# A change to a kernel

A Trainium2 kernel in raw Bass. Each change is traced through the code before it is run; then its result is given, and at the end why.

## The inputs

The reference program's inputs, by name, type and shape:

~~~text
x: float32 [16, 64, 256]
ctx_1024: float32 [16, 1601, 256]
mask_BxS2_bk0: bool [16, 1601]
L0_xattn_g1: float32 [256]
L0_xattn_b1: float32 [256]
L0_xattn_g2: float32 [256]
L0_xattn_b2: float32 [256]
L0_xattn_Wq: float32 [256, 1024]
L0_xattn_Wkv: float32 [256, 2048]
L0_xattn_Wout: float32 [1024, 256]
L0_attn_W_q: float32 [256, 256]
L0_attn_b_q: float32 [256]
L0_attn_W_k: float32 [256, 256]
L0_attn_b_k: float32 [256]
L0_attn_W_v: float32 [256, 256]
L0_attn_b_v: float32 [256]
L0_attn_W_o: float32 [256, 256]
L0_attn_b_o: float32 [256]
L0_ffn_w1: float32 [4, 256, 1024]
L0_ffn_b1: float32 [4, 1024]
L0_ffn_w2: float32 [4, 1024, 256]
L0_ffn_b2: float32 [4, 256]
L0_ffn_wr: float32 [256, 4]
L0_ffn_br: float32 [4]
~~~

## The kernel

This version passes the check below. Parts that the changes do not touch are left out, as marked.

~~~python
from contextlib import ExitStack
import numpy as np
import concourse.bass as bass
from concourse import mybir
ALU = mybir.AluOpType
ACT = mybir.ActivationFunctionType
AX = mybir.AxisListType
F32 = mybir.dt.float32
F32R = mybir.dt.float32r
BF16 = mybir.dt.bfloat16
U8 = mybir.dt.uint8
P = 128
B, L, D = 16, 64, 256
N = 1601
KD = D // P
HX, DX = 16, 64
PAIRS = HX // 2
INNER = HX * DX
E4, HID = 4, 1024
HT = HID // P
ROWS = B * L
RT = ROWS // P
CH = 13
KEYS = CH * P
LAST = N - 1
CPP = 12
TAIL = CPP * P
QTR = KEYS // 4
NEG = -3.0e38
EPS = 1e-5
GROUPS = [(0, 4), (4, 8), (8, 12), (12, 13)]
STAT = [*range(1, CH + 1), 0]
QK_RING = 4
WCOLS = {"wout": (0, PAIRS, D), "wqk": (2048, KD, 2 * D), "wvs": (3072, KD, D), "wos": (3584, KD, D)}
W1_AT, W2_AT = [4096 + 4096 * e for e in range(E4)], [6144 + 4096 * e for e in range(E4)]
WALL = 4096 + 4096 * E4
WPART = WALL // B
HRING = 16
# ... lines 39 to 44 stand in the diff
GELUS = (0, 8, 1, 2, 9, 3, 4, 10, 5, 6, 11, 7, 12, 13, 14, 15)
HL3 = ((0, 0), (0, 1), (1, 0))
X_UNITS = (0, 0, 0, 3, 4, 2, 0, 3, 0, 2, 0, 0, 0)
Y_UNITS = (0, 2, 2, 2, 2, 3, 0, 2, 0, 0, 0, 0, 0)
X_AT = {"W": 6, "P3": 10, "N0": 3, "N1": 7, "S4": 6, "S0": 10, "S1": 12}
Y_AT = {"P7": 9, "N2": 0, "N3": 0, "S2": 3, "S3": 3, "H": (3, 3, 5, 6, 8, 9, 10)}
H_CHUNKS = ((13, 0, 1), (2, 3), (4, 5), (6, 7), (8, 9), (10, 11), (12,))
def plan_x(has_a, has_b, has_next):
    ev = []
    units = [(i, j) for i in range(4) for j in range(4)]
    at = 2
    if has_a:
        ev += [("K", 0, 0), ("K", 1, 0), ("Q", 0), ("K", 0, 1), ("K", 1, 1)]
    for c in range(CH):
        if has_a:
            if c == 1:
                ev += unit_events(0, 0, 0)
            if c == 2:
                ev += [("K", 0, 2), ("K", 1, 2)] + unit_events(0, 1, 0)
            if c == 3:
                ev += [("K", 0, 3), ("K", 1, 3)]
            for i, j in units[at:at + X_UNITS[c]]:
                ev += unit_events(i, j, 0)
            at += X_UNITS[c]
            if c == X_AT["P3"] and has_b:
                ev += [("P", 3)]
# ... lines 71 to 110 left out
            ev += [("P", 7)]
    return ev + [("O", 0)]
def unit_events(i, j, first):
    ev = [("A", i, j)]
    if j == 0 and i < PAIRS - 1:
        ev += [("Q", i + 1)]
    if j == 1 and i > first:
        ev += [("P", i - 1)]
    if j == 3:
        ev += [("E", i)]
    return ev
def has_next(y):
    return ("S", 2) in y
def t_uses(ev):
    return [e for e in ev if e[0] == "T"]
K_BANK = ((0, 1), (2, 3), (2, 3), (3, 3))
X_FIRST, X_MID, X_END = plan_x(True, False, True), plan_x(True, True, True), plan_x(False, True, False)
X_LAST = plan_x(True, True, False)
Y_FIRST, Y_MID, Y_LAST = plan_y(False, True), plan_y(True, True), plan_y(True, False)
USE0 = {e: n for n, e in enumerate(t_uses(X_FIRST + Y_FIRST))}
USE = {e: n for n, e in enumerate(t_uses(X_MID + Y_MID))}
NUSE0, NUSE = len(USE0), len(USE)
USE_END = {e: n for n, e in enumerate(t_uses(X_END))}
assert NUSE % 2 == 0
def load_o(sp, to, o_scratch, n, arrived):
# ... lines 136 to 141 stand in the diff
        sp.dma_start(to[:, :, q, :].bitcast(F32), w_scratch[q].rearrange("p n c -> p (n c)")[:, at:at + k * width]
                     .rearrange("p (k n) -> p k n", k=k)).then_inc(arrived, 16)
class Batch:
    def __init__(self, off, turn=None):
        self.off, self.turn = off, turn
    def lin(self, k, c):
        n = self.off * k + c
        return n if self.turn is None else self.turn * k + n
    def use(self, e):
        if self.turn is None and self.off == 0:
            return USE0[e]
        return self.lin(NUSE, NUSE0 - NUSE + (USE_END if self.off == B else USE)[e])
    def bank(self, e):
        if self.turn is None and self.off == 0:
            return USE0[e] % 2
        return (NUSE0 + (USE_END if self.off == B else USE)[e]) % 2
    def least(self, k, c):
        return self.off * k + c
def wait(eng, sem, batch, k, c):
    assert batch.turn is None or batch.least(k, c) > 0
    if batch.least(k, c) > 0:
        eng.wait_ge(sem, batch.lin(k, c))
def apart(ins, sem):
    return ins.wait_op(sem, 1, "sem-ge")
def periods(eng, step):
# ... lines 167 to 179 left out
def split_pair(pe, out, weights, moving, first, last):
    for n, (a, b) in enumerate(HL3):
        mm = pe.matmul(out, weights(a), moving(b), start=first and n == 0, stop=last and n == 2)
    return mm
# ... lines 184 to 190 left out
class Context:
    def __init__(self, nc, ins, lat_scratch, qk_scratch, W, ctx):
        def sb(name, shape, dt):
            return ctx.enter_context(nc.sbuf_tensor(name, shape, dt))
        def sem(name):
            return ctx.enter_context(nc.semaphore(name))
        self.W, self.rows, self.mask = W, ins["ctx"], ins["mask"]
# ... lines 198 to 305 left out
def block_0(nc, ins, F, W, used, ctx):
    def sb(name, shape, dt):
        return ctx.enter_context(nc.sbuf_tensor(name, shape, dt))
    def sem(name):
        used.append(nc.alloc_semaphore(name))
        return used[-1]
# ... lines 312 to 325 left out
    q_bank = [ctx.enter_context(nc.psum_tensor(f"q_bank{n}", [P, 512], F32)) for n in range(2)]
    qk_bank = [ctx.enter_context(nc.psum_tensor(f"qk_bank{n}", [P, 512], F32)) for n in range(6)]
# ... lines 328 to 340 left out
    qk_full = sem("qk_full0")
# ... lines 342 to 348 left out
    split_of = [wq, wk, W["wv"]]
# ... lines 350 to 361 left out
    block = ctx.enter_context(nc.Block())
    @block.sync
    def _(sp):
# ... lines 365 to 369 left out
        F.load_centre(sp, first, 0)
        for g in range(3):
            F.load_rows(sp, first, 0, g)
        sp.dma_start(W["g1"][:, :], ins["g1"].partition_broadcast(P)).then_inc(g1_in, 16)
        sp.dma_start(W["b1"][:, :], ins["b1x"].partition_broadcast(P)).then_inc(g1_in, 16)
        sp.dma_start(F.mask8[:, :], F.mask[0, :].partition_broadcast(P)).then_inc(F.mask_in, 16)
        sp.wait_ge(lat_done, RT)
        sp.dma_start(F.lat_scratch.rearrange("(t b) l d -> (b l) t d", b=2), x[:, :, :]).then_inc(lat_out, 16)
        sp.wait_ge(wl_done, 1)
        sp.dma_start(raw_of[2], ins["wv"].rearrange("(k p) n -> p k n", p=P)).then_inc(w_in[2], 16)
        sp.wait_ge(lat_out, 16)
        F.load_rows(sp, first, 0, 3)
        for m in range(4 * PAIRS):
            n, k = m // 2, m % 2
            pair, half = n % PAIRS, n // PAIRS
            sp.wait_ge(qk_even, m + 1)
            sp.wait_ge(qk_odd, m + 1)
            at = (2 * pair + k) * 2
            sp.dma_start(F.qk_scratch[:, at:at + 2, 8 * half:8 * half + 8, :].rearrange("p h b l -> p h (b l)"),
                         qk_stage[m % QK_RING]).then_inc(F.qk_out[m % QK_RING], 16)
            if m == 2 * PAIRS + 2:
                for s in range(QK_RING):
                    sp.wait_ge(F.qk_out[s], 16 * (2 * PAIRS // QK_RING))
                F.load_q(sp, 0)
    @block.gpsimd
    def _(pool):
# ... lines 396 to 413 left out
        F.mask_bias(pool, first)
        pool.wait_ge(g1_in, 32)
        F.prepare(pool, first)
        pool.wait_ge(wh_done, 3)
        pool.tensor_tensor(W["wv"][:, :, 1, :], raw_of[2], W["wv"][:, :, 0, :].bitcast(F32), ALU.subtract).then_inc(wv_low, 1)
# ... lines 419 to 423 left out
    def _(dve):
# ... lines 425 to 448 left out
        def gemm(n):
            pair, half = n % PAIRS, n // PAIRS
            s = slice(half * 512, half * 512 + 512)
            dve.wait_ge(gemm_high, n + 1)
            dve.scalar_tensor_tensor(out=qT[:, 1, pair, s], in0=q_bank[n % 2][:, :], scalar=DX ** -0.5,
                                     in1=qT[:, 0, pair, s].bitcast(F32), op0=ALU.mult, op1=ALU.subtract
                                     ).then_inc(gemm_low, 1)
        def absorb(m):
            dve.wait_ge(qk_full, m + 1)
            if m >= QK_RING:
                dve.wait_ge(F.qk_out[m % QK_RING], 16 * (m // QK_RING))
            dve.tensor_copy(qk_stage[m % QK_RING][:, 1, :], qk_bank[2 * (m % 3) + 1][:, :]).then_inc(qk_odd, 1)
        def after(n):
            at = {0: (4, 0, 1), 1: (2,), 3: (3,)}
            for g in at.get(n, ()):
                F.moments(dve, first, g)
        tiles(gemm, absorb, after)
    @block.scalar
    def _(act):
# ... lines 468 to 477 left out
        def gemm(n):
            pair, half = n % PAIRS, n // PAIRS
            act.wait_ge(gemm_full, n + 1)
            act.activation(qT[:, 0, pair, half * 512:half * 512 + 512], q_bank[n % 2][:, :], ACT.Copy, scale=DX ** -0.5
                           ).then_inc(gemm_high, 1)
        def absorb(m):
            act.wait_ge(qk_full, m + 1)
            if m >= QK_RING:
                act.wait_ge(F.qk_out[m % QK_RING], 16 * (m // QK_RING))
            act.activation(qk_stage[m % QK_RING][:, 0, :], qk_bank[2 * (m % 3)][:, :], ACT.Copy).then_inc(qk_even, 1)
        def after(n):
            at = {3: (13, 0, 1), 4: (2, 3), 5: (4, 5), 6: (6, 7), 7: (8, 9), 8: (10, 11), 9: (12,)}
            if n in at:
                F.normalise(act, first, *at[n])
# ... lines 492 to 495 left out
    def _(pe):
# ... lines 497 to 502 left out
            mm.then_inc(lat_full, 1)
        pe.wait_ge(wl_done, 1)
        def gemm(n):
            pair, half = n % PAIRS, n // PAIRS
            s = slice(half * 512, half * 512 + 512)
            pe.wait_ge(lat_low, 2 + 2 * half)
            if n >= 2:
                pe.wait_ge(gemm_low, n - 1)
            for k in range(KD):
                mm = split_pair(pe, q_bank[n % 2][:, :], lambda q: wq[:, k, q, pair * P:(pair + 1) * P],
                                lambda q: latT[k][:, q, s], k == 0, k == KD - 1)
            mm.then_inc(gemm_full, 1)
        def absorb(m):
            n, k = m // 2, m % 2
            pair, half = n % PAIRS, n // PAIRS
            s = slice(half * 512, half * 512 + 512)
            pe.wait_ge(lat_low, 4)
            pe.wait_ge(wl_done, 2)
            pe.wait_ge(gemm_low, n + 1)
            if m >= 3:
                pe.wait_ge(qk_even, m - 2)
                pe.wait_ge(qk_odd, m - 2)
            for r, (a, b) in enumerate(HL3):
                for h in range(2):
                    rows = slice(h * L, h * L + L)
                    mm = pe.matmul(qk_bank[2 * (m % 3) + h][:, :], wk[rows, pair, a, k * P:(k + 1) * P],
# ... lines 529 to 540 stand in the diff
    qk32, q_high, q_done = F.qk32, F.q_high, F.q_done
    keys_done, mask_done, t_full, k_full = F.keys_done, F.mask_done, F.t_full, F.k_full
    keyT = W["keyT"]
    val = sb("val", [P, CH, 2, D], F32R)
    prob = sb("prob", [P, PAIRS, KEYS + 1], F32)
    probT = sb("probT", [P, 3, 2, 512], F32R)
    qkT = W["qkT"]
    outT = sb("outT", [P, KD, 2, 512], F32R)
    o_out, w_out = W["o_out"], W["w_out"]
    w_raw = W["w_raw"]
    w_split = W["w_split"]
    x0next = sb("x0next", [P, KD], F32)
    x0T = sb("x0T", [P, KD], F32)
    maxes = sb("maxes", [P, PAIRS, 5], F32)
# ... lines 555 to 563 stand in the diff
    x0_next = sem("x0_next")
    x0_done = sem("x0_done")
    val_high = sem("val_high")
    score_full = sem("score_full")
    max_done = sem("max_done")
    exp_done = sem("exp_done")
    rsum_done = sem("rsum_done")
    prob_done = sem("prob_done")
    pv_done = sem("pv_done")
    out_high = sem("out_high")
    out_done = [sem(f"out_done{h}") for h in range(2)]
    w_raw_in, w_high, w_low = sem("w_raw_in"), sem("w_high"), sem("w_low")
    nc.clear_and_free_semaphores(used)
    block = ctx.enter_context(nc.Block())
    @block.sync
    def _(sp):
        def load_q_mask(n, index):
            wait(sp, mask_done, n, 2, 0)
            wait(sp, q_done, n, 8, 0)
            if n.turn is None and n.off == 1:
                for s in range(QK_RING):
                    sp.wait_ge(F.qk_out[s], 16 * (4 * PAIRS // QK_RING))
            F.load_q(sp, index)
            sp.dma_start(F.mask8[:, :], F.mask[index, :].partition_broadcast(P)).then_inc(mask_in, 16)
        def store_o(b, h, index):
            wait(sp, out_done[h], b, 2, 0)
            sp.dma_start(o_scratch[h, :, index, :], outT[:, :, :, :].rearrange("p k q n -> p (k q n)").bitcast(F32)
# ... lines 591 to 594 left out
        def store_w(n, index):
            wait(sp, w_low, n, 1, 1)
            sp.dma_start(w_scratch[:, :, index, :].rearrange("q p c -> p q c"), w_split[:, :, :].bitcast(F32)).then_inc(w_out, 16)
        def step(b, x, y):
# ... lines 599 to 607 left out
            if b.off == B:
# ... lines 609 to 612 left out
                load_o(sp, W["o_home"], o_scratch, 0, W["o_in"][0])
                sp.wait_ge(q_done, 8 * B)
                load_o(sp, W["o_fore"], o_scratch, 1, W["o_in"][1])
                load_split(sp, W["wout"], w_scratch, WCOLS["wout"][0], W["self_in"][0])
                sp.wait_ge(val_done, 4 * B)
                sp.dma_start(W["stage"][:, 0:RT, :], ins["x"].rearrange("(t p) d -> p t d", p=P)).then_inc(W["x_in"], 16)
                load_split(sp, W["wqk"], w_scratch, WCOLS["wqk"][0], W["self_in"][1])
            if has_next(y):
                F.load_centre(sp, nxt, nxt.lin(1, 0))
# ... lines 622 to 624 left out
            if has_next(y):
                for g in range(4):
                    F.load_rows(sp, nxt, nxt.lin(1, 0), g)
# ... lines 628 to 635 left out
    def _(pool):
        def step(b, x, y):
            if ("Q", 0) in x and b.off > 0:
                F.mask_bias(pool, b)
# ... lines 640 to 643 left out
            if has_next(y):
                F.prepare(pool, Batch(b.off + 1, b.turn))
        periods(pool, step)
    @block.scalar
    def _(act):
        def half(b, events):
            for e in events:
                kind = e[0]
                if kind == "T":
                    act.wait_ge(t_full, b.use(e) + 1)
                    bank = t_bank[b.bank(e)]
# ... lines 655 to 669 left out
                if kind == "K":
                    k, g = e[1:]
                    a, z = GROUPS[g]
                    bank, at = s_bank[K_BANK[g][k]], 2 * P * k if g == 3 else 0
# ... lines 674 to 684 left out
                if kind == "O":
# ... lines 686 to 689 left out
                    for k in range(KD):
                        act.activation(outT[:, k, 0, :], o_bank[k][:, :], ACT.Identity, bias=x0T[:, k:k + 1]).then_inc(out_high, 1)
                if kind == "N":
# ... lines 693 to 695 left out
                    if b.turn is None and b.off == 0 and g == 0:
                        for s in range(QK_RING):
                            act.wait_ge(F.qk_out[s], 16 * (4 * PAIRS // QK_RING))
                    wait(act, pv_done, b, 26, z - 13)
                    act.activation(val[:, a:z, 0, :], raw[:, a:z, :], ACT.Copy).then_inc(val_high, 1)
                if kind == "H":
                    F.normalise(act, Batch(b.off + 1, b.turn), *e[1:])
        periods(act, lambda b, x, y: (half(b, x), half(b, y)))
    @block.vector
    def _(dve):
        def half(b, events):
            for e in events:
                kind = e[0]
                if kind == "T":
                    dve.wait_ge(t_high, b.use(e) + 1)
                    bank = t_bank[b.bank(e)]
# ... lines 712 to 720 left out
                if kind == "K":
                    k, g = e[1:]
                    a, z = GROUPS[g]
                    bank, at = s_bank[K_BANK[g][k]], 2 * P * k if g == 3 else 0
# ... lines 725 to 727 left out
                if kind == "A":
# ... lines 729 to 736 left out
                    apart(dve.tensor_tensor_reduce(out=prob[:, i, s], in0=s_bank[j][:, 0:QTR], in1=W["bias"][:, s],
                                                   scale=1.0, scalar=NEG, op0=ALU.add, op1=ALU.max,
                                                   accum_out=maxes[:, i, j:j + 1]), mask_done).then_inc(score_out, 1)
                    if j == 3:
                        wait(dve, score_out, b, 32, 4 * i + 4)
                        dve.tensor_reduce(negmax[:, i:i + 1], maxes[:, i, :], AX.X, ALU.max, negate=True
# ... lines 743 to 749 left out
                if kind == "O":
                    h = e[1]
                    for k in range(KD):
                        wait(dve, out_high, b, 4, 2 * h + k + 1 - 4 * h)
                        dve.scalar_tensor_tensor(out=outT[:, k, 1, :], in0=o_bank[k][:, :], scalar=x0T[:, k:k + 1],
# ... lines 755 to 767 left out
                if kind == "S":
                    F.moments(dve, n, e[1])
        periods(dve, lambda b, x, y: (half(b, x), half(b, y)))
    @block.tensor
    def _(pe):
        ident = W["ident"]
        def half(b, events):
            for e in events:
                kind = e[0]
                if kind == "T":
                    bank = t_bank[b.bank(e)]
# ... lines 779 to 788 left out
                if kind == "K":
                    k, g = e[1:]
                    a, z = GROUPS[g]
                    bank, at = s_bank[K_BANK[g][k]], 2 * P * k if g == 3 else 0
# ... lines 793 to 805 left out
                        mm.then_inc(k_full, 1)
                if kind == "A":
                    i, j = e[1:]
                    if j == 0:
                        wait(pe, q_done, b, 8, i + 1)
                    if i == 0:
                        wait(pe, k_done, b, 8, 2 * j + 2)
                    wait(pe, score_out, b, 32, 4 * i + j - 3)
                    for k in range(KD):
                        mm = split_pair(pe, s_bank[j][:, 0:QTR], lambda q: qkT[:, i % 2, k, q, :],
                                        lambda q: keyT[:, k, q, j * QTR:(j + 1) * QTR], k == 0, k == KD - 1)
                    mm.then_inc(score_full, 1)
                if kind == "V":
                    h, c = e[1:]
                    slot, _ = value_bank(h, c)
                    if h == 1 and c < 2:
                        pe.wait_ge(t_done, Batch(b.off - 1, b.turn).use(("T", 2, c)) + 1)
                    else:
                        pe.wait_ge(t_done, b.use(("T", h, c)) + 1)
                    if h == 0 and c % 4 == 0:
                        wait(pe, val_done, b, 4, c // 4 + 1)
                    for k in range(KD):
                        if c == 0:
                            wait(pe, out_done[1 - h], b, 2, k - 1)
                        mm = split_pair(pe, o_bank[k][:, :], lambda q: val[:, c, q, k * P:(k + 1) * P],
# ... lines 831 to 836 stand in the diff
    late = sb("late", [P, KD * 2 * KEYS], F32R)
    late_y = sb("late_y", [P, 4096], F32R)
    with ExitStack() as same:
        hid0 = same.enter_context(nc.sbuf_tensor("hid0", [P, HT, 512], F32))
    wv = sb("wv", [P, KD, 2, INNER], F32R)
    with ExitStack() as same:
        qk32, w_raw, g2, b2 = (same.enter_context(nc.sbuf_tensor(name, shape, F32)) for name, shape in (
            ("qk32", [P, PAIRS, KD, 2, L]), ("w_raw", [P, WPART]), ("g2", [P, D]), ("b2", [P, D])))
    fore = sb("fore", [P, 3072 + WPART], F32R)
    return {"keyT": late[:, :].rearrange("p (k q n) -> p k q n", k=KD, q=2),
            "wout": late[:, 0:4096].rearrange("p (k q n) -> p k q n", k=PAIRS, q=2),
            "hT": [t[:, 2048 * r:2048 * r + 2048].rearrange("p (q n) -> p q n", q=2) for t, n in ((late, 3), (late_y, 2), (fore, 2)) for r in range(n)],
            "lat0": late[:, 4096:6144].rearrange("p (q n) -> p q n", q=2),
            "wq": late[:, 0:4096].rearrange("p (k q n) -> p k q n", k=KD, q=2),
            "wk": late_y[:, 0:4096].rearrange("p (a q n) -> p a q n", a=PAIRS, q=2),
            "wqk": late[:, 4096:6144].rearrange("p (k q n) -> p k q n", k=KD, q=2),
            "w_split": late_y[:, 0:2 * WPART].rearrange("p (q n) -> p q n", q=2),
            "attT": late[:, 6144:6656].rearrange("p (k q n) -> p k q n", k=KD, q=2),
            "o_home": late_y[:, :].rearrange("p (b k q n) -> p b k q n", b=2, k=KD, q=2),
            "wv": wv, "hid0": hid0,
            "qk32": qk32, "w_raw": w_raw, "g2": g2, "b2": b2,
            "qkT": fore[:, 2048 + WPART:3072 + WPART].rearrange("p (z k q n) -> p z k q n", z=2, k=KD, q=2),
            "o_fore": fore[:, 0:4096].rearrange("p (b k q n) -> p b k q n", b=2, k=KD, q=2),
            "xnT": fore[:, 0:2048].rearrange("p (z q k n) -> p z q k n", z=2, q=2, k=KD),
            "wvs": fore[:, 2048:3072].rearrange("p (k q n) -> p k q n", k=KD, q=2),
            "wos": fore[:, 3072:4096].rearrange("p (k q n) -> p k q n", k=KD, q=2),
            "stage": sb("stage", [P, CH + 1, D], F32),
            "bqk": sb("bqk", [P, 2 * D], F32), "bv": sb("bv", [P, D], F32), "bo": sb("bo", [P, D], F32),
            "rot": sb("rot", [P, 2, 8], F32), "causal": sb("causal", [P, L], F32), "vmask": sb("vmask", [P, D], F32),
            "headmask": sb("headmask", [P, HM], F32),
            "o_in": [ctx.enter_context(nc.semaphore(f"o2_in{n}")) for n in range(ORING)],
            "c_in": ctx.enter_context(nc.semaphore("c2_in")),
            "x_in": ctx.enter_context(nc.semaphore("x2_in")),
            "o_out": [ctx.enter_context(nc.semaphore(f"o_out{h}")) for h in range(2)],
            "w_out": ctx.enter_context(nc.semaphore("w_out")),
            "self_in": [ctx.enter_context(nc.semaphore(f"self_in{n}")) for n in range(4)],
            "w1_in": ctx.enter_context(nc.semaphore("w1_in")),
# ... lines 874 to 879 stand in the diff
            "ident": ctx.enter_context(nc.sbuf_tensor("ident", [P, P], F32)),
            "neghalf": ctx.enter_context(nc.sbuf_tensor("neghalf", [P, 16], F32))}
def shared(nc, ctx):
    def sb(name, shape, dt):
        return ctx.enter_context(nc.sbuf_tensor(name, shape, dt))
    return {
        "g1": sb("g1", [P, D], F32),
        "b1": sb("b1", [P, D], F32),
        "bias": sb("bias", [P, KEYS + 1], BF16),
    }
def block_2(nc, ins, o_scratch, w_scratch, bank, x2, xn2T, E, W, ctx):
    def sb(name, shape, dt):
        return ctx.enter_context(nc.sbuf_tensor(name, shape, dt))
    def sem(name):
        return ctx.enter_context(nc.semaphore(name))
    H, DH = 16, D // 16
    x1 = x2
    ysplit = sb("ysplit", [P, 2, PAIRS, 2, L], F32R)
    xn = W["stage"][:, CH - 1:CH + 1, :]
    xnT = W["xnT"]
    wv, wo = W["wvs"], W["wos"]
    qk = sb("qk", [P, 2, 2 * D], F32)
    rc = sb("rc", [P, 2, 2 * D], F32)
    rs = sb("rs", [P, 2, 2 * D], F32)
    rqk = W["stage"][:, RT:RT + 4, :].rearrange("p (r c) d -> p r (c d)", r=2)
    vblk = sb("vblk", [P, 2, 2, D], F32)
    qT = sb("qT", [P, 2, 2, P], F32)
    kpar = sb("kpar", [P, 2, 2, 2, P], F32)
    sc = sb("sc", [P, 2, H, L], F32)
    mx = sb("mx", [P, 2, H], F32)
    sm = sb("sm", [P, 2, H], F32)
    rsm = sb("rsm", [P, 2, H], F32)
    pt = sb("pt", [P, 2, PAIRS, P], F32)
    att = sb("att", [P, 2, D], F32)
    attT = [sb("attT", [P, KD, 2, P], F32R), W["attT"]]
    xn2 = sb("xn2", [P, 2, D], F32)
    st = sb("st2", [P, 2, 2, 6], F32)
    mv = sb("mv2", [P, 2, 2, 2], F32)
    ve = sb("ve2", [P, 2, 2], F32)
    rstd = sb("rstd2", [P, 2, 2], F32)
    wout, wqk, xin = W["wout"], W["wqk"], W["stage"]
    units = [W["o_home"], E["w1"][:, :, :, :].rearrange("p k q n -> p (k q n)").rearrange("p (b k q n) -> p b k q n", b=2, k=KD, q=2),
             E["w2"][:, :, :, :].rearrange("p k q n -> p (k q n)").rearrange("p (b k q n) -> p b k q n", b=2, k=KD, q=2)]
# ... lines 923 to 932 stand in the diff
            for name, lag in (("d3n", 3), ("a2n", 0), ("a1", -1), ("b2", 1), ("y0", -2), ("d3", 3), ("a2", 0), ("c1", 1),
                              ("y1", -2), ("d1", 2), ("b1", 0), ("c1m", 1), ("b1v", 0), ("d2", 2), ("y2", -2), ("c2", 1),
                              ("y3", -2), ("e", 3), ("c3", 1)):
                if 0 <= s - lag < RT:
                    run(name, s - lag)
                if (s, name) in HIDDEN_AT:
                    run("f", HIDDEN_AT.index((s, name)))
    def unit(n):
        return W["o_fore"] if n == 1 else units[n % ORING]
    HIDDEN_AT = ((6, "d2"), (7, "b2"), (7, "d2"), (8, "b2"), (8, "d2"), (9, "d3"), (9, "d1"), (9, "d2"))
# ... lines 943 to 948 stand in the diff
    def doubled(ap):
        return ap.rearrange("p k (b u l) -> p (k b) u l", b=2, u=2)
    class Chain:
        def __init__(self, eng, sem_):
            self.eng, self.sem, self.n = eng, sem_, 0
        def __call__(self, ins):
            self.n += 1
            ins.then_inc(self.sem, 1)
            self.eng.wait_ge(self.sem, self.n)
    block = ctx.enter_context(nc.Block())
    @block.sync
    def _(sp):
        load_o(sp, units[2], o_scratch, 2, o_in[2])
        for n in range(ORING, 2 * RT):
            if n == 2 * RT - 2:
                for h in range(2):
                    sp.wait_ge(W["o_out"][h], 16 * B)
            if n == 4:
                sp.wait_ge(o_in[1], 16)
            else:
                sp.wait_ge(S["y_full"], 2 * (n - ORING) + 2)
            load_o(sp, units[n % ORING], o_scratch, n, o_in[n % ORING])
            if n == 4:
                sp.wait_ge(S["y_full"], 4)
                load_split(sp, wv, w_scratch, WCOLS["wvs"][0], w_in[2])
                load_split(sp, wo, w_scratch, WCOLS["wos"][0], w_in[3])
# ... lines 975 to 980 left out
        sp.wait_ge(S["y_full"], 2 * (2 * RT - 2))
        load_split(sp, E["w1"], w_scratch, W1_AT[0], W["w1_in"])
        sp.wait_ge(S["y_full"], 2 * (2 * RT - 1))
        load_split(sp, E["w2"], w_scratch, W2_AT[0], W["w2_in"])
    @block.scalar
    def _(act):
        def run(name, t):
            z = t % 2
            if name[0] == "y":
                piece = int(name[1])
                act.wait_ge(S["y_full"], 4 * t + piece + 1)
                if t >= 1:
                    act.wait_ge(S["x1_full"], t)
                for u in range(2):
                    rows = slice(u * L, u * L + L)
                    copy = act.activation(ysplit[rows, 0, 2 * piece:2 * piece + 2, :, :].rearrange("p a b l -> p (a b) l"),
                                          heads_of(bank[y_bank(t, piece)])[rows, :, u, :], ACT.Copy)
                copy.then_inc(S["y_high"], 1)
            if name == "a2":
                act.wait_ge(S["xnT_full"], t + 1)
                if t >= 2:
                    act.wait_ge(S["v_full"], t - 1)
                act.activation(doubled(xnT[:, z, 0, :, :]), twice(bank[0][:, D:2 * D]), ACT.Copy
                               ).then_inc(S["xnT_high"], 1)
# ... lines 1005 to 1042 left out
    def _(pool):
# ... lines 1044 to 1049 left out
        def run(name, t):
            z = t % 2
            if name == "a1":
                moments(0, z, t, "a_stat", "a_rstd")
# ... lines 1054 to 1057 left out
            if name == "b1":
                pool.wait_ge(S["qk_biased"], t + 1)
# ... lines 1060 to 1068 left out
                pool.wait_ge(S["v_masked"], t + 1)
                pool.tensor_tensor(vblk[:, z, :, :], vblk[:, z, :, :], bv[:, :].unsqueeze(1).to_broadcast([P, 2, D]), ALU.add
                                   ).then_inc(S["v_done"], 1)
                pool.wait_ge(S["xn_done"], t + 1)
# ... lines 1073 to 1077 left out
    def _(dve):
# ... lines 1079 to 1083 left out
        def run(name, t):
            z = t % 2
            if name[0] == "y":
                piece = int(name[1])
                dve.wait_ge(S["y_high"], 4 * t + piece + 1)
                for u in range(2):
                    rows = slice(u * L, u * L + L)
                    high, rest = (ysplit[rows, q, 2 * piece:2 * piece + 2, :, :].rearrange("p a b l -> p (a b) l") for q in range(2))
                    last = dve.tensor_tensor(rest, heads_of(bank[y_bank(t, piece)])[rows, :, u, :], high.bitcast(F32), ALU.subtract)
                last.then_inc(S["y_low"], 1)
            if name == "a1":
                dve.wait_ge(S["x1_full"], t + 1)
                dve.tensor_tensor(x1[:, t, :], bank[0][:, 0:D], xin[:, t, :], ALU.add).then_inc(S["x1_done"], 1)
                dve.wait_ge(S["x1_done"], t + 1)
                link(dve.bn_stats(st[:, 0, z, :], x1[:, t, :]))
                dve.bn_aggr(mv[:, 0, z, :], st[:, 0, z, :]).then_inc(S["a_stat"], 1)
            if name == "a2n":
                dve.wait_ge(S["a_rstd"], t + 1)
                if t >= 2:
                    dve.wait_ge(S["xnT_full"], t - 1)
                dve.tensor_scalar(xn[:, z, :], x1[:, t, :], mv[:, 0, z, 0:1], rstd[:, 0, z:z + 1], ALU.subtract, ALU.mult
                                  ).then_inc(S["xn_done"], 1)
            if name == "a2":
                dve.wait_ge(S["xnT_high"], t + 1)
                low(doubled(xnT[:, z, 1, :, :]), twice(bank[0][:, D:2 * D]), doubled(xnT[:, z, 0, :, :]), "xnT_low")
            if name == "b1":
                dve.wait_ge(S["qk_full"], t + 1)
                if t >= 2:
                    dve.wait_ge(S["rot_done"], 2 * t - 2)
                dve.tensor_tensor(qk[:, z, :], bank[2][:, :], bqk[:, :], ALU.add).then_inc(S["qk_biased"], 1)
            if name == "b1v":
                dve.wait_ge(S["v_full"], t + 1)
                if t >= 2:
                    dve.wait_ge(S["pv_full"], t - 1)
                dve.tensor_tensor(vblk[:, z, :, :], bank[3][:, :].rearrange("p (b d) -> p b d", b=2),
                                  vmask[:, :].unsqueeze(1).to_broadcast([P, 2, D]), ALU.mult).then_inc(S["v_masked"], 1)
# ... lines 1120 to 1126 left out
            if name == "c1m":
                dve.wait_ge(S["s_add"], 4 * t + 4)
                link(dve.tensor_reduce(mx[:, z, :], sc[:, z, :, :], AX.X, ALU.max))
                dve.tensor_tensor(sc[:, z, :, :], sc[:, z, :, :], mx[:, z, :].unsqueeze(2).to_broadcast([P, H, L]),
                                  ALU.subtract).then_inc(S["s_max"], 1)
            if name == "c2":
                dve.wait_ge(S["s_exp"], t + 1)
                link(dve.tensor_reduce(sm[:, z, :], sc[:, z, :, :], AX.X, ALU.add))
# ... lines 1135 to 1155 left out
                    dve.wait_ge(S["xn2T_full"], t - 1)
                dve.tensor_scalar(xn2[:, z, :], x2[:, t, :], mv[:, 1, z, 0:1], rstd[:, 1, z:z + 1], ALU.subtract, ALU.mult
                                  ).then_inc(S["xn2_done"], 1)
            if (name, t) == ("d3", 0):
                dve.wait_ge(S["wr_high"], 1)
                dve.tensor_tensor(E["wr"][:, :, 1, :], E["wrraw"][:, :, :], E["wr"][:, :, 0, :].bitcast(F32), ALU.subtract
                                  ).then_inc(S["wr_low"], 1)
            if name == "d3":
                dve.wait_ge(S["xn2T_high"], t + 1)
                low(xn2T[:, :, 1, t * P:(t + 1) * P], bank[7][:, 0:D].rearrange("p (k x) -> p k x", k=KD),
                    xn2T[:, :, 0, t * P:(t + 1) * P], "xn2T_low")
        stages(run)
    @block.tensor
    def _(pe):
        ident = W["ident"]
        def run(name, t):
            z = t % 2
            if name == "a1":
                pe.wait_ge(w_in[0], 32)
                pe.wait_ge(S["y_low"], 4 * t + 4)
                if t >= 1:
                    pe.wait_ge(S["x1_done"], t)
                if t >= 2:
                    pe.wait_ge(S["xnT_low"], t - 1)
                for a in range(PAIRS):
# ... lines 1181 to 1200 stand in the diff
                if t >= 1:
                    pe.wait_ge(S["xnT_low"], t)
                for k in range(KD):
                    mm = pe.transpose(bank[0][:, D + k * P:D + (k + 1) * P], xn[:, z, k * P:(k + 1) * P], ident[:, :])
                mm.then_inc(S["xnT_full"], 1)
            if name == "b1":
                pe.wait_ge(S["xnT_low"], t + 1)
                pe.wait_ge(w_in[1], 32)
                pe.wait_ge(w_in[2], 32)
                if t >= 1:
                    pe.wait_ge(S["qT_done"], 3 * t)
                for k in range(KD):
                    mm = split_pair(pe, bank[2][:, :], lambda q: xnT[:, z, q, k, L:L + P], lambda q: wqk[:, k, q, :],
                                    k == 0, k == KD - 1)
                mm.then_inc(S["qk_full"], 1)
                if t >= 1:
                    pe.wait_ge(S["v_masked"], t)
                    pe.wait_ge(S["s_add"], 4 * t)
                for b in range(2):
                    for k in range(KD):
                        mm = split_pair(pe, bank[3][:, b * D:(b + 1) * D],
                                        lambda q: xnT[:, z, q, k, b * P:(b + 1) * P],
                                        lambda q: wv[:, k, q, :], k == 0, k == KD - 1)
                mm.then_inc(S["v_full"], 1)
            if name == "b2":
                pe.wait_ge(S["rot_done"], 2 * t + 2)
                pe.wait_ge(S["qk_biased"], t + 1)
# ... lines 1228 to 1230 left out
            if name == "c1":
                pe.wait_ge(S["qT_done"], 3 * t + 3)
                pe.wait_ge(S["v_masked"], t + 1)
# ... lines 1234 to 1261 left out
            if name == "d1":
                pe.wait_ge(S["att_done"], t + 1)
                if t == 0:
                    pe.wait_ge(S["y_low"], 4 * TWO_BANKS)
# ... lines 1266 to 1270 left out
            if name == "d2":
                pe.wait_ge(S["attT_low"], t + 1)
                pe.wait_ge(w_in[3], 32)
                for k in range(KD):
                    mm = split_pair(pe, bank[7][:, 0:D], lambda q: attT[z][:, k, q, :], lambda q: wo[:, k, q, :],
# ... lines 1276 to 1282 left out
            if name == "e":
                pe.wait_ge(S["xn2T_low"], t + 1)
                pe.wait_ge(S["wr_low"], 1)
                for k in range(KD):
                    mm = split_pair(pe, bank[5][:, LOGITS_AT + E4 * t:LOGITS_AT + E4 * t + E4],
# ... lines 1288 to 1290 left out
            if name == "f":
                pe.wait_ge(W["w1_in"], 32)
                pe.wait_ge(S["xn2T_low"], RT // 2)
                if t == 0:
                    pe.wait_ge(S["y_low"], 4 * RT)
                else:
                    pe.wait_ge(W["h_raw"], t)
                for k in range(KD):
                    mm = split_pair(pe, bank[1][:, :], lambda q: E["w1"][:, k, q, t * P:(t + 1) * P],
# ... lines 1300 to 1302 left out
def block_3(nc, ins, out, w_scratch, gate_scratch, bank, x2, xn2T, E, W, ctx):
    def sb(name, shape, dt):
        return ctx.enter_context(nc.sbuf_tensor(name, shape, dt))
    def sem(name):
        return ctx.enter_context(nc.semaphore(name))
# ... lines 1308 to 1310 left out
    kept = W["stage"][:, :, :].rearrange("p c d -> p (c d)").rearrange("p (r n) -> p r n", r=7)
    hid = [t[:, r, :] for t, n in ((W["hid0"], HT), (kept, 7), (own, 1)) for r in range(n)]
# ... lines 1313 to 1345 left out
    y_full = sem("y_full")
# ... lines 1347 to 1355 left out
    block = ctx.enter_context(nc.Block())
    @block.sync
    def _(sp):
# ... lines 1359 to 1365 left out
        for e in range(1, E4):
            sp.wait_ge(h_full, 16 * e)
            load_split(sp, w1, w_scratch, W1_AT[e], w1_in)
            sp.wait_ge(y_full, 4 * e)
            sp.wait_ge(c_step, 16 * e)
            load_split(sp, w2, w_scratch, W2_AT[e], w2_in)
# ... lines 1372 to 1376 left out
    def _(act):
# ... lines 1378 to 1409 left out
        for half in range(2):
            for k in range(KD):
                act.wait_ge(y_full, 4 * E4 - 4 + 2 * half + k + 1)
                act.activation(ysum[:, half, k, :], ybank[half][k][:, :], ACT.Copy).then_inc(y_out, 1)
    @block.vector
    def _(dve):
# ... lines 1416 to 1425 left out
        link(dve.tensor_reduce(top[:, :, :], logit[:, :, :], AX.X, ALU.max))
        dve.tensor_tensor(gate[:, :, :], logit[:, :, :], top[:, :, :].to_broadcast([P, RT, E4]), ALU.subtract
                          ).then_inc(g_max, 1)
        for e in range(E4):
# ... lines 1430 to 1433 left out
            link(dve.tensor_reduce(rank[:, :, e:e + 1], cmp[:, :, :], AX.X, ALU.add))
# ... lines 1435 to 1437 left out
        link(dve.tensor_reduce(gsum[:, :, :], gate[:, :, :], AX.X, ALU.add))
# ... lines 1439 to 1500 left out
    def _(pe):
        ident = W["ident"]
        def hidden(e, m):
# ... lines 1504 to 1506 left out
            for k in range(KD):
                mm = split_pair(pe, hbank[m % 2][:, :], lambda q: w1[:, k, q, t * P:(t + 1) * P],
                                lambda q: xn2T[:, k, q, HALF[half]], k == 0, k == KD - 1)
            mm.then_inc(h_full, 1)
        def project(e, half, k):
            for t in range(HT):
                if k == 0:
                    wait(pe, h_done, e, 16, 8 * half + t + 1)
                mm = split_pair(pe, ybank[half][k][:, :], lambda q: w2[:, t, q, k * P:(k + 1) * P],
                                lambda q: hT[t][:, q, HALF[half]], e.off == 0 and t == 0, e.off == E4 - 1 and t == HT - 1)
            mm.then_inc(y_full, 1)
# ... lines 1518 to 1539 left out
                        pe.wait_ge(diag_done, 4 * half + 4)
                        for t in range(4):
                            mm = pe.matmul(rbank[half][:, t * P:(t + 1) * P], ones[:, :], diag[:, 4 * half + t, :],
                                           start=True, stop=True)
                        mm.then_inc(gate0_full, 1)
            wait(pe, w2_in, e, 32, 32)
            if e.off == 0:
                pe.wait_ge(logit_done, 1)
                pe.wait_ge(gateT_out, 1)
            for half in range(2):
                for k in range(KD):
                    project(e, half, k)
                    if e.off == E4 - 1 and (half, k) == (0, 1):
                        pe.wait_ge(c_step, 2 * HT * E4)
                        pe.matmul(rbank[0][:, 0:D], ones[:, :], cacc[:, :], start=True, stop=True).then_inc(c_full, 1)
                    if e.off == E4 - 1 and (half, k) == (1, 0):
                        for t in range(4):
                            give_back(t)
        for t in range(4, RT):
            give_back(t)
def build(nc, ins, out, lat_scratch, qk_scratch, o_scratch, w_scratch, gate_scratch):
    with ExitStack() as ctx:
        W = constants(nc, ctx)
        with ExitStack() as cross:
            X = W | shared(nc, cross)
            F = Context(nc, ins, lat_scratch, qk_scratch, X, cross)
# ... lines 1566 to 1575 stand in the diff
                ("w1", [P, KD, 2, HID], F32R), ("w2", [P, HT, 2, D], F32R), ("wrraw", [P, KD, E4], F32), ("wr", [P, KD, 2, E4], F32R), ("br", [P, E4], F32),
                ("b1", [P, E4, HT], F32), ("b2", [P, E4, D], F32))}
            with ExitStack() as c:
                block_2(nc, ins, o_scratch, w_scratch, bank, x2, xn2T, E, W, c)
            with ExitStack() as c:
                block_3(nc, ins, out, w_scratch, gate_scratch, bank, x2, xn2T, E, W, c)
def kernel(**inputs):
    import concourse.bacc as bacc
    from concourse.bass_utils import run_bass_kernel_spmd
    def flat(name):
        return np.ascontiguousarray(inputs[name])
    def lay(a):
        return np.ascontiguousarray(a)
    order = np.array([h * 16 + i for h in range(16) for i in (*range(0, 16, 2), *range(1, 16, 2))])
    wkv = flat("L0_xattn_Wkv")
    mask = flat("mask_BxS2_bk0")
    mask = np.concatenate([mask[:, :TAIL].reshape(B, P, CPP).transpose(0, 2, 1).reshape(B, TAIL), mask[:, TAIL:]], 1)
    half = np.arange(8, dtype=np.float32)
    theta = np.float32(1.0) / np.float32(10000.0) ** (half / np.float32(8))
    angle = (np.arange(P) % L).astype(np.float32)[:, None] * theta[None, :]
    parts = np.arange(P)
    w1, w2 = flat("L0_ffn_w1"), flat("L0_ffn_w2")
    split = [flat("L0_xattn_Wout"), np.concatenate([flat("L0_attn_W_q")[order], flat("L0_attn_W_k")[order]], 0).T,
             flat("L0_attn_W_v").T, flat("L0_attn_W_o").T, *(w[e] for e in range(E4) for w in (w1, w2))]
    arrays = {
        "x": lay(flat("x").reshape(ROWS, D)), "ctx": flat("ctx_1024"), "mask": lay(mask),
        "g1": flat("L0_xattn_g1"), "b1x": flat("L0_xattn_b1"), "g2": flat("L0_xattn_g2"), "b2x": flat("L0_xattn_b2"),
        "wq": flat("L0_xattn_Wq"), "wkT": lay(wkv[:, :INNER].T), "wv": lay(wkv[:, INNER:]),
# ... lines 1604 to 1615 left out
    in_map, ins = {}, {}
    for name, a in arrays.items():
        in_map[f"in_{name}"] = a
        ins[name] = nc.dram_tensor(f"in_{name}", a.shape, mybir.dt.from_np(a.dtype), kind="ExternalInput").ap()
    out = nc.dram_tensor("out", (ROWS, D), F32, kind="ExternalOutput").ap()
    lat_scratch = nc.dram_tensor("lat_scratch", (B, L, D), F32, kind="Internal").ap()
    qk_scratch = nc.dram_tensor("qk_scratch", (P, PAIRS * KD * 2, B, L), F32, kind="Internal").ap()
    o_scratch = nc.dram_tensor("o_scratch", (2, P, B, KD * 2 * 512), F32, kind="Internal").ap()
    w_scratch = nc.dram_tensor("w_scratch", (2, P, B, WPART), F32, kind="Internal").ap()
    gate_scratch = nc.dram_tensor("gate_scratch", (E4 * RT, P), F32, kind="Internal").ap()
    build(nc, ins, out, lat_scratch, qk_scratch, o_scratch, w_scratch, gate_scratch)
    r = run_bass_kernel_spmd(nc, [in_map], core_ids=[0])
    return r.results[0]["out"].reshape(B, L, D)
~~~

## The check

Each version is built for the chip and then run in the instruction-level simulator with its race detector on. The run must end, and the outputs must be finite and agree with the reference within bounds. A version can fail by a data race, a semaphore race, a deadlock, NaN or inf, wrong values, a read of memory that it has not written, or a refusal by the build. The simulator fills memory that was never written with NaN and refuses most reads of bytes that still belong to an earlier tile. The race detector takes semaphore waits and drains, with what follows from them, as order. Queue order serves between TensorE's matmuls and transposes, except in the row-tile case below; on another engine it does not order a compute instruction's write after an earlier compute instruction's read, whatever the distance. It also counts as data races, when nothing orders them, two engines on one PSUM bank and 32-partition quadrant, reads included; two matmuls from different row tiles of one tiling mode into one bank and quadrant; and two Pool instructions in which different Q7 cores both read or both write the same 16 partitions, the cores being counted from each operand's start partition. A wait on an engine's compute instruction covers its earlier compute instructions. Most reads of SBUF or PSUM bytes last written under another tensor's name are refused, padding included.

## Change 1, to the kernel above

~~~diff
--- before.py
+++ after.py
@@ -39,6 +39,7 @@
 LOGITS_AT = 288
 ORING = 3
 TWO_BANKS = 4
+FIRST_BANK = (1, 2, 3)
 S_BANK = (4, 5, 6, 3)
 HM = 2
 GATE_AT = (12, 13)
@@ -136,6 +137,13 @@
     rt, h = n // 2, n % 2
     sp.dma_start(to.rearrange("p b k q n -> p b (k q n)").bitcast(F32),
                  o_scratch[h, :, 2 * rt:2 * rt + 2, :]).then_inc(arrived, 16)
+def project_piece(pe, banks, wv, unit, piece):
+    for i in range(2):
+        pair, a = 2 * piece + i, 2 * (piece % 2) + i
+        for k in range(KD):
+            mm = split_pair(pe, banks[:, i * 2 * P:(i + 1) * 2 * P], lambda q: wv[:, k, q, pair * P:(pair + 1) * P],
+                            lambda q: unit[:, :, k, q, a * P:(a + 1) * P], k == 0, k == KD - 1)
+    return mm
 def load_split(sp, to, w_scratch, at, arrived):
     k, width = to.shape[1], to.shape[3]
     for q in range(2):
@@ -529,12 +537,10 @@
                                    qT[rows, b, pair, s], start=r == 0, stop=r == 2)
             mm.then_inc(qk_full, 1)
         tiles(gemm, absorb, lambda n: None)
-def block_1(nc, ins, F, o_scratch, w_scratch, shared, used, ctx):
+def block_1(nc, ins, F, o_scratch, w_scratch, bank_of, shared, used, ctx):
     W = shared
     def sb(name, shape, dt):
         return ctx.enter_context(nc.sbuf_tensor(name, shape, dt))
-    def ps(name):
-        return ctx.enter_context(nc.psum_tensor(name, [P, 512], F32))
     def sem(name):
         return ctx.enter_context(nc.semaphore(name))
     raw, xn0, q_in, mask_in, val_done, score_out = F.raw, F.xn0, F.q_in, F.mask_in, F.val_done, F.score_out
@@ -555,9 +561,7 @@
     negmax = sb("negmax", [P, PAIRS], F32)
     psum_ = sb("psums", [P, PAIRS], F32)
     rsum = sb("rsum", [P, PAIRS], F32)
-    s_bank = [ps(f"s_bank{n}") for n in range(4)]
-    t_bank = [ps(f"t_bank{n}") for n in range(2)]
-    o_bank = [ps(f"o_bank{n}") for n in range(2)]
+    s_bank, t_bank, o_bank = bank_of[0:4], bank_of[4:6], bank_of[6:8]
     t_high = sem("t_high")
     t_done = sem("t_done")
     k_high, k_done = sem("k_high"), sem("k_done1")
@@ -831,6 +835,9 @@
                                         lambda q: probT[:, slot, q, :], c == 0, c == CH - 1)
                     mm.then_inc(pv_done, 1)
         periods(pe, lambda b, x, y: (half(b, x), half(b, y)))
+        for piece, place in enumerate(FIRST_BANK):
+            pe.wait_ge(W["o_in"][piece // 2], 16)
+            project_piece(pe, s_bank[place], W["wv"], (W["o_home"], W["o_fore"])[piece // 2], piece).then_inc(W["y_full"], 1)
 def constants(nc, ctx):
     def sb(name, shape, dt):
         return ctx.enter_context(nc.sbuf_tensor(name, shape, dt))
@@ -874,6 +881,7 @@
             "w2_in": ctx.enter_context(nc.semaphore("w2_in")),
             "r_in": ctx.enter_context(nc.semaphore("r_in")),
             "b_in": ctx.enter_context(nc.semaphore("b_in")),
+            "y_full": ctx.enter_context(nc.semaphore("y2_full")),
             "h_full": ctx.enter_context(nc.semaphore("h_full")),
             "h_raw": ctx.enter_context(nc.semaphore("h_raw")),
             "logit_full": ctx.enter_context(nc.semaphore("logit_full")),
@@ -923,10 +931,11 @@
     bqk, bv, bo, rot, causal, vmask, headmask = (W[n] for n in ("bqk", "bv", "bo", "rot", "causal", "vmask", "headmask"))
     w_in, c_in, x_in, o_in = W["self_in"], W["c_in"], W["x_in"], W["o_in"]
     pool_mask = sem("pool_mask")
-    names = ("y_full y_high y_low x1_full x1_done a_stat a_rstd xn_done xnT_full xnT_high xnT_low qk_full v_full qk_biased v_masked "
+    names = ("y_high y_low x1_full x1_done a_stat a_rstd xn_done xnT_full xnT_high xnT_low qk_full v_full qk_biased v_masked "
              "rot_done v_done x1b_done r_full qT_done s_add s_full s_max s_exp sum_done p_full p_out pv_full att_done "
              "attT_full attT_high attT_low o_full x2_done d_stat d_rstd xn2_done xn2T_full xn2T_high xn2T_low wr_high wr_low").split()
     S = {n: sem(n) for n in names}
+    S["y_full"] = W["y_full"]
     own = {n: sem(f"own_{n}") for n in ("dve", "pool")}
     def stages(run):
         for s in range(-2, RT + 3):
@@ -943,6 +952,8 @@
     def twice(ap):
         return ap.rearrange("p (a l) -> p a l", l=L).unsqueeze(2).to_broadcast([P, 2 * KD, 2, L])
     def y_bank(t, piece):
+        if t == 0:
+            return (*FIRST_BANK, 7)[piece]
         return (1, 7)[piece % 2] if t < TWO_BANKS else 1
     def heads_of(ap):
         return ap[:, :].rearrange("p (c u l) -> p c u l", u=2, l=L)
@@ -1181,20 +1192,13 @@
                     mm = split_pair(pe, bank[0][:, 0:D], lambda q: ysplit[:, q, a, :, :].rearrange("p b l -> p (b l)"),
                                     lambda q: wout[:, a, q, :], a == 0, a == PAIRS - 1)
                 mm.then_inc(S["x1_full"], 1)
-            if name[0] == "y":
+            if name[0] == "y" and (t or int(name[1]) >= len(FIRST_BANK)):
                 piece = int(name[1])
                 n = 2 * t + piece // 2
                 pe.wait_ge(o_in[n % ORING], 16 * (n // ORING + 1))
-                evicted = 4 * t + piece - (1 if t < TWO_BANKS else 0)
-                if evicted > 0:
-                    pe.wait_ge(S["y_low"], evicted)
-                for i in range(2):
-                    pair, a = 2 * piece + i, 2 * (piece % 2) + i
-                    for k in range(KD):
-                        mm = split_pair(pe, bank[y_bank(t, piece)][:, i * 2 * P:(i + 1) * 2 * P],
-                                        lambda q: W["wv"][:, k, q, pair * P:(pair + 1) * P],
-                                        lambda q: unit(n)[:, :, k, q, a * P:(a + 1) * P], k == 0, k == KD - 1)
-                mm.then_inc(S["y_full"], 1)
+                if t:
+                    pe.wait_ge(S["y_low"], 4 * t + piece - (1 if t < TWO_BANKS else 0))
+                project_piece(pe, bank[y_bank(t, piece)], W["wv"], unit(n), piece).then_inc(S["y_full"], 1)
             if name == "a2":
                 pe.wait_ge(S["xn_done"], t + 1)
                 pe.wait_ge(S["x1_done"], min(t + 2, RT))
@@ -1566,10 +1570,10 @@
             used = []
             with ExitStack() as c:
                 block_0(nc, ins, F, X, used, c)
+            bank = [ctx.enter_context(nc.psum_tensor(f"bank{n}", [P, 512], F32)) for n in range(8)]
             with ExitStack() as c:
-                block_1(nc, ins, F, o_scratch, w_scratch, X, used, c)
+                block_1(nc, ins, F, o_scratch, w_scratch, bank, X, used, c)
         with ExitStack() as kept:
-            bank = [kept.enter_context(nc.psum_tensor(f"late_bank{n}", [P, 512], F32)) for n in range(8)]
             x2 = kept.enter_context(nc.sbuf_tensor("x2", [P, RT, D], F32))
             xn2T = kept.enter_context(nc.sbuf_tensor("xn2T", [P, KD, 2, ROWS], F32R))
             E = {name: kept.enter_context(nc.sbuf_tensor("ffn_" + name, shape, dt)) for name, shape, dt in (
~~~

### Trace

**Step 1. The hunks.**
- `FIRST_BANK = (1, 2, 3)`: new constant.
- `project_piece`: the y matmul loop as a function; it writes columns 0:256 and 256:512 of one bank and reads `wv` and a unit.
- `block_1` takes `bank_of`; `ps` goes; `s_bank`, `t_bank`, `o_bank` become `bank0..3`, `bank4..5`, `bank6..7`.
- PE tail of block 1: three pieces into `s_bank[1]`, `[2]`, `[3]`, waiting on `o_in[0]`, `o_in[0]`, `o_in[1]`, each incrementing `y_full`.
- `y_full` moves to `constants`; `S["y_full"]` points to it.
- `y_bank(0, piece)` becomes 1, 2, 3, 7.
- Block 2 PE skips pieces 0 to 2 of t = 0; the `y_low` wait stays only for t ≥ 1.
- `build`: the eight banks are allocated once on `ctx`, after block 0, for blocks 1 to 3.

**Step 2. PSUM space and names.** Block 0's 2 + 6 banks are freed when its `ExitStack` closes, before `bank0..7` are entered, so the count is 8 of 8. The banks enter `ctx` while `cross` is open and outlive it, but the printed allocations on `cross` are SBUF tensors and semaphores, not PSUM. The allocator's code is not printed. Blocks 1 and 2 now use the same tensor names, so ACT's read of `bank1` in block 2 finds bytes written under `bank1`.

**Step 3. Operands of the tail.** Piece 0: pairs 0, 1, a = 0, 1, `o_home`. Piece 1: pairs 2, 3, a = 2, 3, `o_home`. Piece 2: pairs 4, 5, a = 0, 1, `o_fore`. The old code used n = piece // 2 and `unit(0) = o_home`, `unit(1) = o_fore`, the same. The moving operand is [P, 2, 128], giving 256 columns. The `start` of i = 1 clears the bank's bits only after group i = 0 has finished all six matmuls; the Trainium skill, "PSUM — Partial Sum Buffer", states that this clears bits and leaves data. Values agree.

**Step 4. Are the inputs ordered?** `load_o(... W["o_home"] ..., 0, W["o_in"][0])` and `load_o(... W["o_fore"] ..., 1, W["o_in"][1])` are the only loads on those semaphores in block 1, so 16 means landed. `wv` low is written by Pool in block 0 (`wv_low`), and the printed block 1 lines do not touch `wv`. Does anything overwrite `o_fore` while piece 2 reads it? `wvs` and `wos` lie in `fore` and load after `sp.wait_ge(S["y_full"], 4)`, which piece 3 raises after pieces 0 to 2 in PE order. Closed.

**Step 5. Deadlock in the tail?** SP issues both loads at `b.off == B`, the second after `q_done >= 8 * B`. Q events belong to the periods that PE finishes before the tail. The waits before the first load (lines 609 to 612) are left out; in the passing version they are met by block 1's periods, and the tail sits behind all of PE's period work, so it delays none of them. No cycle.

**Step 6. Do the tail writes race with block 1 readers of `s_bank[1..3]`?** The last printed readers are DVE's A event (`in0=s_bank[j][:, 0:QTR]`) and the K evacuations on ACT and DVE, for batch 15 in period 15. `X_END = plan_x(False, True, False)` has no A or K event. In period 16 PE waits `t_done >= Batch(b.off - 1).use(("T", 2, c)) + 1` for c < 2 and `t_done >= b.use(("T", 1, c)) + 1` up to c = 12. DVE's T handler follows `t_high`, and the late uses come in DVE's program after every A and K of period 15. A wait on an engine's compute instruction covers its earlier compute instructions, so DVE's reads are ordered; ACT's K reads precede its `t_high` increments, which DVE waited on. The line that increments `t_done` (712 to 720) is left out, as is `value_bank`; whether T or O events use `s_bank` in X_END is not printed, and the printed lines name only `t_bank` and `o_bank`. The final O evacuation reads `bank6`, `bank7`, which the tail avoids.

**Step 7. Semaphore counts.** `y_full` is 3 on entry to block 2, and piece 3 of t = 0 makes 4. ACT waits `4t + piece + 1`: 1, 2, 3, 4, then 5 for t = 1, up to 32 at t = 7. SP's waits `2 * (n - 3) + 2` are 2 for n = 3 (pieces 0, 1 read `o_home`, done), 6 for n = 5, and 28, 30 at the end. One engine increments in order. `clear_and_free_semaphores(used)` holds only block 0's semaphores; `y2_full` is allocated in `constants`. Carrying counts over a block edge is what `o_in` relies on, since block 2 PE waits on `o_in[1] >= 16` from a block 1 load.

**Step 8. Piece 3 of t = 0 into `bank7` with no `y_low` wait.** The old wait was `y_low >= 2`, since piece 1 used bank 7; piece 1 now sits in bank 2. The previous users of `bank7` are block 1's O reads. The old piece 0 wrote bank 1 with `evicted = -1`, hence no wait, so the edge is the order here; its code is not printed. Other block 2 users of bank 7: d1 at t = 0 waits `y_low >= 16`, and d2, d3 follow it. Does the lost wait carry anything else? a1(0) waits `y_low >= 4` itself.

**Step 9. t ≥ 1.** t = 1, piece 0 writes bank 1 after `y_low >= 3`; bank 1's last reader is DVE piece 0 of t = 0 (count 1). Piece 1 writes bank 7 after `y_low >= 4`, which is piece 3's read. Piece 2 waits 5, covering t = 1 piece 0. From t = 4, bank 1 with `4t + piece`: 16 at t = 4, 31 at the last. Unchanged.

**Step 10. Banks 2 and 3 now hold y data until evacuated.** Who writes them next? Stage order: s = −2 runs y(0); s = −1 runs a1(0), then y(1); s = 0 runs a2(0), b1(0). b1(0) writes `bank[2]` and `bank[3]`. PE has already passed `pe.wait_ge(S["y_low"], 4 * t + 4)` = 4 in a1(0), so DVE's reads of pieces 1 and 2 are done, and ACT's through `y_high`. b2, c1 (`S_BANK` includes 3) have lag 1 and come later. ACT and DVE on one bank are kept apart by `dve.wait_ge(S["y_high"], 4t + piece + 1)`. ACT piece 1 reads bank 2 while DVE reads bank 1 and PE writes bank 7: distinct banks.

**Step 11. Forecast.** No fault follows from the printed lines. The riskiest new access is the tail's write into `s_bank[1..3]`, closed by the `t_done` waits in PE's last V events; the reuse of banks 2 and 3 is closed by `y_low >= 4` in a1(0). The residual risk lies in unprinted X_END handlers and allocation order. The version is expected to pass.

Verdict before the run: it passes the check (chance of passing: 80 in 100).

### Result

The version passed the check. It also gave the right result on a Trainium2 chip.

## Why change 1 passed

A near version read memory that it had not written, or went out of bounds:

~~~text
RuntimeError: Attempt to read data for psum tensor late_bank1 (id: 18) accessed memory that's potentially conflicting with
  - s_bank1 (line 545, 
~~~

From that version to this one:

~~~diff
--- before.py
+++ after.py
@@ -538,10 +538,8 @@
             mm.then_inc(qk_full, 1)
         tiles(gemm, absorb, lambda n: None)
-def block_1(nc, ins, F, o_scratch, w_scratch, shared, used, ctx):
+def block_1(nc, ins, F, o_scratch, w_scratch, bank_of, shared, used, ctx):
     W = shared
     def sb(name, shape, dt):
         return ctx.enter_context(nc.sbuf_tensor(name, shape, dt))
-    def ps(name):
-        return ctx.enter_context(nc.psum_tensor(name, [P, 512], F32))
     def sem(name):
         return ctx.enter_context(nc.semaphore(name))
@@ -564,7 +562,5 @@
     psum_ = sb("psums", [P, PAIRS], F32)
     rsum = sb("rsum", [P, PAIRS], F32)
-    s_bank = [ps(f"s_bank{n}") for n in range(4)]
-    t_bank = [ps(f"t_bank{n}") for n in range(2)]
-    o_bank = [ps(f"o_bank{n}") for n in range(2)]
+    s_bank, t_bank, o_bank = bank_of[0:4], bank_of[4:6], bank_of[6:8]
     t_high = sem("t_high")
     t_done = sem("t_done")
@@ -1575,8 +1571,8 @@
             with ExitStack() as c:
                 block_0(nc, ins, F, X, used, c)
+            bank = [ctx.enter_context(nc.psum_tensor(f"bank{n}", [P, 512], F32)) for n in range(8)]
             with ExitStack() as c:
-                block_1(nc, ins, F, o_scratch, w_scratch, X, used, c)
+                block_1(nc, ins, F, o_scratch, w_scratch, bank, X, used, c)
         with ExitStack() as kept:
-            bank = [kept.enter_context(nc.psum_tensor(f"late_bank{n}", [P, 512], F32)) for n in range(8)]
             x2 = kept.enter_context(nc.sbuf_tensor("x2", [P, RT, D], F32))
             xn2T = kept.enter_context(nc.sbuf_tensor("xn2T", [P, KD, 2, ROWS], F32R))
~~~

The weak point is the data that now crosses the block edge in PSUM. Block 1's tail writes pieces 0 to 2 with `project_piece(pe, s_bank[place], ...)` for `FIRST_BANK = (1, 2, 3)`. Block 2's ACT and DVE read them as `bank[y_bank(t, piece)]` at t = 0, and block 2's PE no longer writes them first.

The deciding rule comes from the check: most reads of bytes last written under another tensor's name are refused. The near version wrote under `s_bank1`, made by `ps(f"s_bank{n}")`, and read under `late_bank1`; its message names both tensors. The first such read is likely ACT's copy of piece 0, since `y_bank(0, 0)` is 1. The message shows that the two tensors overlap, so the bytes were likely the right ones; no chip run of that version is shown.

The original kernel also had `s_bank` and `late_bank`. There block 2's PE wrote each piece into `late_bank1` or `late_bank7` before ACT's wait on `y_full` let the read go.

Here `bank = [ctx.enter_context(nc.psum_tensor(f"bank{n}", ...))]` is allocated once, after block 0, and `s_bank, t_bank, o_bank = bank_of[0:4], bank_of[4:6], bank_of[6:8]` puts write and read on one tensor. Order comes from `y_full`, moved to `constants`: 3 after the tail, against ACT's waits of 1, 2 and 3.

The trace in hindsight. Step 2 decided it: the tail's write and ACT's read both fall under `bank1`. Step 11 ranked the tail's race with earlier readers highest, while the near version failed on the naming point of step 2.

Step 2 rested on the unprinted allocator, step 5 on SP's left-out waits before the first `load_o`, step 6 on the unprinted `t_done` increment and `X_END` handlers, steps 7 and 8 on the unprinted block edge. The pass settles these for the build and the race detector: the allocation order is accepted, the run ends, `y_full` carries over, and the unwaited write of `bank7` is ordered. The chip run gave the right result.

To carry over. When a change moves a PSUM write into an earlier block and leaves its reader in a later one, check that both name the same `psum_tensor`, allocated on a scope that spans both blocks, and that the semaphore between them lives as long.
